# LoRA and image-prompt cross-attention with top-2 routed expert feed-forward

A Trainium2 kernel in raw Bass, and a series of changes to it. Each change is traced through the code, then its result is given.

The kernel runs cross-attention over 16 batches of 256 tokens, adds the residual, normalises again and routes each token to two of eight experts. Every engine has its own stream with one body per batch; work on batch b-1's routing and batch b+1's queries and keys is woven into batch b's attention. Activation writes the high fp16 halves, Vector or Pool the low halves, PE multiplies into eight PSUM banks, and Pool scatters finished rows to rows_dram by indirect DMA. After the last batch the engines run an expert feed-forward over the scattered rows. In these bodies order between engines comes from counting semaphores whose targets, but for a few constants, are linear in b.

## The inputs

The reference program's inputs, by name, type and shape:

~~~text
x: float32 [16, 256, 256]
ctx_768: float32 [16, 77, 192]
L0_xattn_Wq: float32 [256, 1024]
L0_xattn_Wk: float32 [192, 1024]
L0_xattn_Wv: float32 [192, 1024]
L0_xattn_Wo: float32 [1024, 256]
L0_xattn_bo: float32 [256]
L0_xattn_q_down: float32 [256, 32]
L0_xattn_q_up: float32 [32, 1024]
L0_xattn_q_alpha: float32 [1]
L0_xattn_k_down: float32 [192, 32]
L0_xattn_k_up: float32 [32, 1024]
L0_xattn_k_alpha: float32 [1]
L0_xattn_v_down: float32 [192, 32]
L0_xattn_v_up: float32 [32, 1024]
L0_xattn_v_alpha: float32 [1]
L0_xattn_o_down: float32 [1024, 32]
L0_xattn_o_up: float32 [32, 256]
L0_xattn_o_alpha: float32 [1]
L0_xattn_Wk_ipa: float32 [192, 1024]
L0_xattn_Wv_ipa: float32 [192, 1024]
L0_ffn_gate_w: float32 [256, 8]
L0_ffn_w1: float32 [8, 256, 512]
L0_ffn_w2: float32 [8, 512, 256]
~~~

## The kernel

This version passes the check below. Parts that the changes do not touch are left out, as marked.

~~~python
from contextlib import ExitStack
import concourse.bass as bass
from concourse import mybir
F32 = mybir.dt.float32
F16 = mybir.dt.float16
U32 = mybir.dt.uint32
I32 = mybir.dt.int32
ALU = mybir.AluOpType
ACT = mybir.ActivationFunctionType
AX = mybir.AxisListType.X
P = 128
BATCH, SEQ, DM = 16, 256, 256
HEADS, DH = 16, 64
ID = HEADS * DH
CD, CTX, IPA = 192, 77, 4
ORG = CTX - IPA
RANK = 32
EXPERTS, DFF = 8, 512
PAIRS = HEADS // 2
KD = DM // P
CDR = CD - P
TILES = BATCH * SEQ // P
TPB = SEQ // P
KEYS = HEADS * CTX
WSCALE = 64.0
PSCALE = 64.0
LN_EPS = 1e-5
HPB = 4
FW = 1024
TOKENS = BATCH * SEQ
TOPK = 2
FT = DFF // P
RT = 256
SUB = RT // P
NT = (TOPK * TOKENS + EXPERTS * (RT - 1)) // RT
REGION = TOKENS + RT
ROW = 2 * DM + 8 + 8
META = 2 * DM
UNROLL = 4
def build(nc, x, ctx_t, wq, wk, wv, wo, bo, q_down_t, q_up, q_alpha, k_down_t, k_up, k_alpha,
          v_down_t, v_up, v_alpha, o_down_t, o_up, o_alpha, wk_ipa, wv_ipa, gate_w, ffn_w, out):
    stack = ExitStack()
    with stack:
        def sb(name, shape, dt):
            return stack.enter_context(nc.sbuf_tensor(name, shape, dt))
        def sem(name):
            return stack.enter_context(nc.semaphore(name))
# ... lines 48 to 79 left out
        cstage = (ot_s[:].rearrange("p a m n -> p (a m n)").bitcast(F32),
                  ffnw[:].rearrange("p a e n -> p (a e n)")[:, 28672:28672 + 2 * BATCH * CTX].bitcast(F32))
        stats = prob_flat[:, 0:6 * TILES].rearrange("p (t s) -> p t s", s=6)
        ln_tmp = prob_flat[:, 6 * TILES:12 * TILES].rearrange("p (s t) -> p s t", s=6)
        early = ffnw[:, :, :, :].rearrange("p a e n -> p (a e n)")
        kipaw = early[:, 0:4096].rearrange("p (a k n) -> p a k n", a=2, k=KD)
        vipaw = early[:, 4096:8192].rearrange("p (a k n) -> p a k n", a=2, k=KD)
        vipa_s = early[0:BATCH * IPA, 8192:8192 + 2 * ID].rearrange("p (a n) -> p a n", a=2)
        lora = early[0:RANK, 10240:10240 + 2 * 9216].bitcast(F32)
        ups = {"q": lora[:, 0:1024], "k": lora[:, 1024:2048], "v": lora[:, 2048:3072], "o": lora[:, 3072:3328]}
        downs = {"q": lora[:, 3328:3584], "k": lora[:, 3584:3776], "v": lora[:, 3776:3968],
                 "o": lora[:, 3968:4992]}
        hold = sb("hold", [P, 1], F32)
        hold_p = sb("hold_p", [P, 2], F32)
        minus_half = sb("minus_half", [P, TPB], F32)
        eps = sb("eps", [P, TPB], F32)
        minus_one = sb("minus_one", [P, TPB], F32)
        ident_h = sb("ident_h", [P, P], F16)
        before = sb("before", [P, P], F16)
        ones = sb("ones", [P, P], F16)
        ln2 = sb("ln2", [P, TPB, 2], F32)
        ln2_s = sb("ln2_s", [P, 3, TPB], F32)
        st2 = sb("st2", [P, TPB, 6], F32)
        x2n = sb("x2n", [P, TPB, DM], F32)
        x2t = sb("x2t", [P, KD, SEQ], F32)
        row_words = sb("row_words", [P, TPB, ROW // 2], I32)
        row = row_words[:].bitcast(F16)
        tok = sb("tok", [P, TILES], I32)
        top = sb("top", [P, TPB, EXPERTS], F32)
        top_i = sb("top_i", [P, TPB, EXPERTS], U32)
        gap = sb("gap", [P, TPB], F32)
        gap_exp = sb("gap_exp", [P, TPB], F32)
        w_sum = sb("w_sum", [P, TPB], F32)
        w_a = sb("w_a", [P, TPB], F32)
        picks = sb("picks", [P, TOPK, TPB, EXPERTS], F16)
        place = sb("place", [P, TPB, EXPERTS], F32)
        picked = sb("picked", [P, TOPK, TPB, EXPERTS], F32)
        slot_i = sb("slot_i", [P, TOPK, TPB], I32)
        next_row = sb("next_row", [P, EXPERTS], F32)
        counts = sb("counts", [P, EXPERTS], F32)
# ... lines 120 to 130 left out
        ps = stack.enter_context(nc.psum_tensor("ps", [P, 8, 512], F32))
        ps_s, ps_a, ps_b = ps[:, 0:3, :], ps[:, 3:6, :], ps[:, 6:8, :]
        rows_dram = nc.dram_tensor("rows_dram", (EXPERTS * REGION + RT, ROW // 2), I32, kind="Internal").ap()
        vipa_dram = nc.dram_tensor("vipa_dram", (BATCH, IPA, 2, ID), F16, kind="Internal").ap()
# ... lines 135 to 236 left out
        POOL_JOBS = [2, 4, 5]
        SLOTS = 4
# ... lines 239 to 243 left out
        def job_parts(j):
            if j in ("q", "o"):
                return [(P, 0, 2048)]
            return [(P, 0, 1024), (CDR, 1024, 2048)]
        def dst_flat(j, part):
            return job_dst[j][:, part].rearrange("p k n -> p (k n)")
        xg_words = prob[:].rearrange("p t n -> p (t n)").bitcast(I32)[:, 0:UNROLL * SUB * ROW // 2].rearrange(
# ... lines 251 to 270 left out
        def probs_bank(k):
            return ps[:, (0, 1, 2, 3, 7, 0, 1, 2)[k], :]
        def queries_bank(k):
            return ps[:, (6, 7, 4, 6)[k], :]
        def keys_bank(k):
            return ps[:, 5 + k, :]
        def values_bank(k):
            return ps[:, (7, 4)[k], :]
        def scores_bank(half, m):
            return ps[:, 2 * half + m // 4, m % 4 * CTX:(m % 4 + 1) * CTX]
        def heads_bank(k):
            return ps[:, 4 + k, :]
# ... lines 283 to 304 left out
        def ffn_sp(sp):
            fill_up(sp, range(0, EXPERTS, 2))
            sp.wait_ge(tab_done, 2)
            sp.wait_ge(scattered, 16 + 16 * TOPK * TILES)
            sp.wait_ge(pad_in, 16 * EXPERTS)
            def load(t, slot):
# ... lines 311 to 313 left out
            def step(t, j):
                if isinstance(t, int) and t + UNROLL >= NT:
                    return
                sp.wait_ge(wt_done, 2 * t + 2)
                load(t + UNROLL, j % UNROLL)
# ... lines 319 to 323 left out
        def ffn_pool(pool):
            pool.wait_ge(acc_in, 16 * BATCH)
            pool.wait_ge(tab_done, 2)
            def step(t, j):
                p = j % 2
                started = not (isinstance(t, int) and t < 3)
                before_expert = pool.value_load(adds_before[:, bass.ds(t, 1)], min_val=1, max_val=16 * SUB * NT
                                                ) if started else 16 * SUB
                pool.wait_ge(y_done, t + 1)
                if not (isinstance(t, int) and t < 2):
                    pool.wait_ge(added[p], landed_before(t, j, 2))
                if not (isinstance(t, int) and t < 1):
                    pool.wait_ge(held, t)
                    pool.wait_ge(added[1 - p], before_expert)
                pool.tensor_tensor(hold_p[:, 1:2], zero8[:, 0:1], zero8[:, 1:2], ALU.add).then_inc(held, 1)
                for c in range(SUB):
                    pool.indirect_dma_start(
                        out_rows, bass.IndirectOffsetOnAxis(ap=token_of[:, j % UNROLL, c:c + 1], axis=0),
                        y_sb[:, j % UNROLL, c, :], None, bounds_check=TOKENS - 1, oob_is_err=False,
                        compute_op=ALU.add).then_inc(added[p], 16)
            run_tiles(pool, step)
# ... lines 345 to 348 left out
        def ffn_pe(pe, product):
            def weights_of(t):
                return pe.value_load(table[0:1, 1, bass.ds(t, 1)], min_val=0, max_val=EXPERTS - 1)
            def transposes(t, j):
                pe.wait_ge(tile_in[j % UNROLL], 16 * (t // UNROLL + 1) if isinstance(t, int) else tile_wait(t, j))
                if not (isinstance(t, int) and t < 2):
                    pe.wait_ge(tx_copied, t - 1)
# ... lines 356 to 388 left out
            def step(t, j):
                if not (isinstance(t, int) and t + 2 >= NT):
                    transposes(t + 2, j + 2)
                if not (isinstance(t, int) and t + 1 >= NT):
                    hidden(t + 1, j + 1)
                down(t, j)
            pe.wait_ge(fw_split, 2 * EXPERTS)
            pe.wait_ge(tab_done, 1)
            transposes(0, 0)
# ... lines 398 to 400 left out
        def ffn_act(act):
            def hidden(t, j):
                for half in (0, 1):
                    act.wait_ge(h_mm, 2 * t + half + 1)
                    if not (isinstance(t, int) and t < 1):
                        act.wait_ge(h_split, 2 * t - 1 + half)
                    act.activation(h32[:, half, :], h_ps(j, half), ACT.Silu, scale=1 / WSCALE).then_inc(silu_done, 1)
                    act.wait_ge(silu_done, 2 * t + half + 1)
                    if not (isinstance(t, int) and t < 2):
                        act.wait_ge(y_mm, t - 1)
                    act.activation(hs[:, j % 2, 0, 2 * half:2 * half + 2, :].rearrange("p f n -> p (f n)"),
                                   h32[:, half, :], ACT.Copy).then_inc(h_hi, 1)
            def step(t, j):
                if not (isinstance(t, int) and t + 1 >= NT):
                    hidden(t + 1, j + 1)
# ... lines 416 to 418 left out
        def ffn_dve(dve):
# ... lines 420 to 425 left out
            step_tab(dve.tensor_tensor(counts[:], next_row[:], reg0[:], ALU.subtract))
            dve.wait_ge(row_lo, BATCH + 1)
            step_tab(dve.tensor_tensor(ge, counts[:].unsqueeze(2).to_broadcast([P, EXPERTS, TOKENS // RT]),
                                       steps_of[:].unsqueeze(1).to_broadcast([P, EXPERTS, TOKENS // RT]), ALU.is_gt))
# ... lines 430 to 462 left out
            def low(t, j):
                for half in (0, 1):
                    dve.wait_ge(h_hi, 2 * t + half + 1)
                    dve.tensor_tensor(hs[:, j % 2, 1, 2 * half:2 * half + 2, :].rearrange("p f n -> p (f n)"),
                                      h32[:, half, :],
                                      hs[:, j % 2, 0, 2 * half:2 * half + 2, :].rearrange("p f n -> p (f n)"),
                                      ALU.subtract).then_inc(h_split, 1)
            def result(t, j):
                dve.wait_ge(y_mm, t + 1)
# ... lines 472 to 476 left out
            def step(t, j):
                if not (isinstance(t, int) and t + 2 >= NT):
                    rows_in(t + 2, j + 2)
                if not (isinstance(t, int) and t + 1 >= NT):
                    low(t + 1, j + 1)
                meta_in(t, j)
                result(t, j)
# ... lines 484 to 489 left out
        def _(sp):
# ... lines 491 to 496 left out
            def load_job(n):
# ... lines 498 to 500 left out
                if j in ("q", "o"):
# ... lines 502 to 504 left out
                    for c in (0, 1):
                        ks = slice(c * nk // 2, (c + 1) * nk // 2)
                        sp.dma_start(dst[:, ks], src[:, ks]).then_inc(pst_in[slot], 16)
                else:
                    sp.dma_start(stage[slot][:, 0:ID], job_src[j][0:P, :]).then_inc(pst_in[slot], 16)
                    sp.dma_start(stage[slot][0:CDR, ID:2 * ID], job_src[j][P:CD, :]).then_inc(pst_in[slot], 16)
# ... lines 511 to 526 left out
            load_x(3)
            sp.dma_start(bo_sb[:], bo.rearrange("(a n) -> a n", a=1).to_broadcast([P, DM])).then_inc(misc_in, 16)
            sp.dma_start(gate_f[:], gate_w.rearrange("(k p) e -> p k e", p=P)).then_inc(misc_in, 16)
            load_job(4)
            load_job(5)
            sp.wait_ge(ipa_split, 4)
            sp.dma_start(vipa_dram.rearrange("b i a n -> (b i) a n"), vipa_s).then_inc(vipa_out, 16)
            sp.wait_ge(vipa_out, 16)
            sp.wait_ge(zeroed, 1)
            sp.dma_start(v_s[ORG:CTX, :, :], vipa_dram[0]).then_inc(vipa_in, 16)
            def store_x1(b):
                sp.wait_ge(x1_done, b + 1)
                sp.dma_start(out_rows[bass.ds(b * SEQ, SEQ), :].rearrange("(t p) d -> p t d", p=P),
                             x_sb[:, bass.ds(b * TPB, TPB), :]).then_inc(acc_in, 16)
            def body(b, first, last):
                if not first:
                    sp.wait_ge(fw_split, b)
                else:
                    sp.wait_ge(ipa_split, 4)
                sp.dma_start(wstage[:], ffn_w[b]).then_inc(fw_in, 16)
                if not first:
                    store_x1(b - 1)
                if not last:
                    sp.wait_ge(pv_mm, 4 * b + 4)
                    sp.dma_start(v_s[ORG:CTX, :, :], vipa_dram[bass.ds(b + 1, 1)].rearrange("a i h n -> (a i) h n")
                                 ).then_inc(vipa_in, 16)
            body(0, True, False)
            with sp.Fori(1, BATCH - 1) as b:
                body(b, False, False)
            body(BATCH - 1, False, True)
            store_x1(BATCH - 1)
            ffn_sp(sp)
        @block.gpsimd
        def _(pool):
            pool.memset(ident[:], 0.0).then_inc(consts, 1)
            pool.iota(iota8[:], [[1, EXPERTS]], base=0, channel_multiplier=0,
                      allow_small_or_imprecise_dtypes=True).then_inc(consts, 1)
            pool.wait_ge(consts, 2)
            pool.affine_select(out=ident[:], in_=ident[:], compare_op=ALU.not_equal, fill=1.0, base=0,
                               pattern=[[-1, P]], channel_multiplier=1).then_inc(consts, 1)
            pool.memset(row_words[:], 0).then_inc(pad_made, 1)
            pool.wait_ge(pad_made, 1)
            pool.iota(row_words[:, :, META // 2:META // 2 + 1], [[0, SUB], [0, 1]], base=TOKENS,
                      channel_multiplier=0).then_inc(pad_made, 1)
            pool.wait_ge(pad_made, 2)
            pool.dma_start(rows_dram[EXPERTS * REGION:EXPERTS * REGION + RT, :].rearrange("(c p) n -> p c n", p=P),
                           row_words[:]).then_inc(scattered, 16)
            pool.memset(ident_h[:], 0.0).then_inc(consts2, 1)
            pool.memset(before[:], 0.0).then_inc(consts2, 1)
            pool.memset(ones[:], 1.0).then_inc(consts2, 1)
            pool.iota(next_row[:], [[REGION, EXPERTS]], base=0, channel_multiplier=0,
                      allow_small_or_imprecise_dtypes=True).then_inc(consts2, 1)
            pool.memset(zero8[:], 0.0).then_inc(consts2, 1)
            pool.iota(tok[:], [[P, TILES]], base=0, channel_multiplier=1).then_inc(consts2, 1)
            pool.iota(reg0[:], [[REGION, EXPERTS]], base=0, channel_multiplier=0,
                      allow_small_or_imprecise_dtypes=True).then_inc(consts2, 1)
            pool.iota(steps_of[:], [[RT, TOKENS // RT]], base=0, channel_multiplier=0,
                      allow_small_or_imprecise_dtypes=True).then_inc(consts2, 1)
            pool.iota(tnum[:], [[1, NT]], base=0, channel_multiplier=0,
                      allow_small_or_imprecise_dtypes=True).then_inc(consts2, 1)
            pool.wait_ge(consts2, 9)
            pool.affine_select(out=ident_h[:], in_=ident_h[:], compare_op=ALU.not_equal, fill=1.0, base=0,
# ... lines 589 to 607 left out
            def shift(b, t):
                pool.wait_ge(mx_done, 2 * b + t + 1)
                for v, w, n in keys(t):
                    last = pool.tensor_tensor(v, v, mx[:, t, w, :].unsqueeze(2).to_broadcast([P, HEADS, n]),
                                              ALU.subtract)
                last.then_inc(shifted, 1)
            def normalise(b, t):
                pool.wait_ge(rc_done, 2 * b + t + 1)
                for v, w, n in keys(t):
                    last = pool.tensor_tensor(v, v, rc[:, t, w, :].unsqueeze(2).to_broadcast([P, HEADS, n]),
                                              ALU.mult)
                last.then_inc(p_ready, 1)
            def rstd_2(b):
                pool.wait_ge(consts2, 14)
                pool.wait_ge(ag2_done, b + 1)
                pool.tensor_tensor(ln2_s[:, 0, :], ln2[:, :, 1], eps[:], ALU.add).then_inc(var2, 1)
                pool.tensor_tensor(ln2_s[:, 1, :], ln2[:, :, 0], minus_one[:], ALU.mult)
                pool.wait_ge(var2, 2 * b + 1)
                pool.tensor_tensor(ln2_s[:, 2, :], ln2_s[:, 0, :], minus_half[:], ALU.pow).then_inc(var2, 1)
                pool.wait_ge(var2, 2 * b + 2)
                pool.tensor_tensor(ln2_s[:, 1, :], ln2_s[:, 1, :], ln2_s[:, 2, :], ALU.mult).then_inc(rstd2, 1)
            def row_low(b):
                pool.wait_ge(row_hi, b + 1)
                pool.tensor_tensor(row[:, :, DM:2 * DM], x2n[:], row[:, :, 0:DM], ALU.subtract).then_inc(row_lo, 1)
            def router_gap(b):
                pool.wait_ge(top_done, b + 1)
                pool.tensor_tensor(gap[:], top[:, :, 1], top[:, :, 0], ALU.subtract).then_inc(gap_done, 1)
            def weigh_picks(b):
                meta = row[:, :, META:META + 8].bitcast(F32)
                pool.wait_ge(scattered, 64 * b + 16)
                pool.wait_ge(picks_done, b + 1)
                pool.wait_ge(gap_expd, b + 1)
                pool.tensor_tensor(w_sum[:], gap_exp[:], minus_one[:], ALU.subtract).then_inc(weigh, 1)
                pool.tensor_copy(meta[:, :, 1], top_i[:, :, 0])
                pool.tensor_copy(row[:, :, META:META + 8].bitcast(I32)[:, :, 0], tok[:, bass.ds(b * TPB, TPB)])
                pool.wait_ge(weigh, 3 * b + 1)
                pool.tensor_tensor(w_a[:], w_sum[:], minus_one[:], ALU.pow).then_inc(weigh, 1)
                pool.wait_ge(weigh, 3 * b + 2)
                pool.tensor_tensor(meta[:, :, 3], w_a[:], gap_exp[:], ALU.mult).then_inc(weigh, 1)
                pool.wait_ge(weigh, 3 * b + 3)
                pool.tensor_tensor(meta[:, :, 2], w_a[:], meta[:, :, 3], ALU.subtract).then_inc(row_meta, 1)
            def scatter(b):
                pool.wait_ge(slots, b + 2)
                pool.wait_ge(row_meta, b + 1)
                pool.wait_ge(row_lo, b + 2)
                pool.tensor_tensor(hold_p[:, 0:1], zero8[:, 0:1], zero8[:, 1:2], ALU.add)
                for pick in range(TOPK):
                    for t in range(TPB):
                        pool.indirect_dma_start(
                            rows_dram, bass.IndirectOffsetOnAxis(ap=slot_i[:, pick, t:t + 1], axis=0),
                            row_words[:, t, :], None).then_inc(scattered, 16)
            def body(b):
                first, settled = isinstance(b, int) and b == 0, not (isinstance(b, int) and b < 2)
                shift(b, 0)
                shift(b, 1)
                normalise(b, 0)
                if not first:
                    rstd_2(b - 1)
                normalise(b, 1)
                if settled:
                    scatter(b - 2)
                pool.wait_ge(fw_hi, b + 1)
                fw = [ffnw[:, part, bass.ds(b, 1), :].rearrange("p e n -> p (e n)") for part in (0, 1)]
                pool.tensor_tensor(fw[1], wstage[:], fw[0], ALU.subtract).then_inc(fw_split, 1)
                if not first:
                    router_gap(b - 1)
                pool.wait_ge(xn_done, b + 1)
                xb = x_sb[:, bass.ds(b * TPB, TPB), :]
                pool.tensor_tensor(xb, xb, bo_sb[:].unsqueeze(1).to_broadcast([P, TPB, DM]), ALU.add
                                   ).then_inc(bo_added, 1)
                if not first:
                    row_low(b - 1)
                    weigh_picks(b - 1)
            pool.wait_ge(misc_in, 32)
            body(0)
            body(1)
            with pool.Fori(2, BATCH) as b:
                body(b)
            scatter(BATCH - 2)
            pool.wait_ge(fw_split, BATCH)
            pool.memset(pad_rows, 0).then_inc(pad_made, 1)
            pool.iota(earlier, [[16 * SUB, (NT + 1) // 2], [16 * SUB, 2]], base=-16 * SUB, channel_multiplier=0,
                      allow_small_or_imprecise_dtypes=True).then_inc(pad_made, 1)
            pool.wait_ge(pad_made, 4)
            pool.iota(pad_rows[:, :, META // 2:META // 2 + 1], [[0, SUB], [0, 1]], base=TOKENS,
                      channel_multiplier=0).then_inc(pad_made, 1)
            rstd_2(BATCH - 1)
            router_gap(BATCH - 1)
            row_low(BATCH - 1)
            weigh_picks(BATCH - 1)
            scatter(BATCH - 1)
            ffn_pool(pool)
        def ipa_k_hi(act):
            act.wait_ge(ipa_mm, 1)
            act.activation(kipa_s[:, 0].rearrange("p m b i -> p (m b i)"), ps_s[:, 0, :], ACT.Copy,
                           scale=1 / WSCALE).then_inc(ipa_hi, 1)
        def ipa_v_hi(act):
            act.wait_ge(ipa_mm, 2)
            act.activation(vipa_s[:, 0, :], ps_s[0:BATCH * IPA, 1:3, :].rearrange("p c n -> p (c n)"), ACT.Copy,
                           scale=1 / WSCALE).then_inc(ipa_hi, 1)
        @block.scalar
        def _(act):
            def split_job(n):
                j, slot = jobs[n], n % SLOTS
                if j in lora_jobs:
                    act.wait_ge(lora_add, 4 * lora_jobs.index(j) + 4)
                else:
                    act.wait_ge(pst_in[slot], 32 * (n // SLOTS + 1))
                scale = WSCALE
                if n in POOL_JOBS:
                    for rows, lo, hi in job_parts(j):
                        last = act.activation(stage[slot][0:rows, lo:hi], stage[slot][0:rows, lo:hi], ACT.Copy,
                                              scale=WSCALE)
                    last.then_inc(w_scaled, 1)
                    act.wait_ge(w_scaled, POOL_JOBS.index(n) + 1)
                    scale = 1.0
                for rows, lo, hi in job_parts(j):
                    last = act.activation(dst_flat(j, 0)[0:rows, lo:hi], stage[slot][0:rows, lo:hi], ACT.Copy,
                                          scale=scale)
                last.then_inc(w_hi, 1)
            def hi_of(dst, src, scale, ready, n, done):
                act.wait_ge(ready, n)
                act.activation(dst, src, ACT.Copy, scale=scale).then_inc(done, 1)
            def normalise_x(b):
                for t in range(TPB):
                    tile = b * TPB + t
                    last = act.activation(
                        xn[:, t, :], x_sb[:, bass.ds(tile, 1), :].rearrange("p t d -> p (t d)"), ACT.Identity,
                        bias=ln_mean[:, bass.ds(tile, 1)], scale=ln_rstd[:, bass.ds(tile, 1)])
                last.then_inc(xn_done, 1)
            def xt(b):
                hi_of(xt_s[:, 0].rearrange("p k n -> p (k n)"), x_bank, 1.0, xt_mm, b + 1, xt_hi)
            def q(b, k):
                hi_of(q_s[:, 0, 2 * k:2 * k + 2, :].rearrange("p m n -> p (m n)"), queries_bank(k),
                      1 / WSCALE, q_mm, 4 * b + k + 1, q_hi)
# ... lines 743 to 756 left out
            def copy_scores(b, t):
                act.wait_ge(s_mm, 2 * b + t + 1)
                heads = prob[:, t, :].rearrange("p (c m two j) -> p two c m j", c=2, m=4, two=2)
                for half in (0, 1):
                    last = act.activation(heads[:, half],
                                          ps[:, 2 * half:2 * half + 2, 0:4 * CTX].rearrange("p c (m j) -> p c m j",
                                                                                            m=4), ACT.Copy)
                last.then_inc(s_copied, 1)
            def exp(b, t):
                act.wait_ge(shifted, 2 * b + t + 1)
                act.activation(prob[:, t, :], prob[:, t, :], ACT.Exp, scale=DH ** -0.5).then_inc(exp_done, 1)
            def pt(b, k):
                t, h = k // 4, HPB * (k % 4)
                hi_of(pt_s[0:CTX, 0, h:h + HPB, t * P:t * P + P],
                      probs_bank(k)[0:CTX, :].rearrange("p (h n) -> p h n", h=HPB), PSCALE, t_mm, 8 * b + k + 1,
                      pt_hi)
            def ot(b, k):
                hi_of(ot_s[:, 0, 2 * k:2 * k + 2, :].rearrange("p m n -> p (m n)"), heads_bank(k),
                      1 / (PSCALE), pv_mm, 4 * b + k + 1, ot_hi)
            def normalise_2(b):
                act.wait_ge(rstd2, b + 1)
                for t in range(TPB):
                    last = act.activation(
                        x2n[:, t, :], x_sb[:, bass.ds(b * TPB + t, 1), :].rearrange("p t d -> p (t d)"), ACT.Identity,
                        bias=ln2_s[:, 1, t:t + 1], scale=ln2_s[:, 2, t:t + 1])
                last.then_inc(x2n_done, 1)
            def row_high(b):
                act.wait_ge(x2n_done, b + 1)
                act.wait_ge(scattered, 64 * b + 16)
                act.activation(row[:, :, 0:DM], x2n[:], ACT.Copy).then_inc(row_hi, 1)
            def x2t_copy(b):
                act.wait_ge(x2_mm, b + 1)
                act.activation(x2t[:].rearrange("p k n -> p (k n)"), x2_bank, ACT.Copy).then_inc(x2_copied, 1)
            def gap_e(b):
                act.wait_ge(gap_done, b + 1)
                act.activation(gap_exp[:], gap[:], ACT.Exp).then_inc(gap_expd, 1)
            def body(b, first, last, x_left):
                copy_scores(b, 0)
                if not last:
                    xt(b + 1)
                act.wait_ge(fw_in, 16 * b + 16)
                act.activation(wstage[:], wstage[:], ACT.Copy, scale=WSCALE).then_inc(fw_scaled, 1)
                act.wait_ge(fw_scaled, b + 1)
                act.activation(ffnw[:, 0, bass.ds(b, 1), :].rearrange("p e n -> p (e n)"), wstage[:], ACT.Copy
                               ).then_inc(fw_hi, 1)
                copy_scores(b, 1)
                exp(b, 0)
                if x_left:
                    normalise_x(b + 2)
                if not last:
                    q(b + 1, 0)
                    q(b + 1, 1)
                exp(b, 1)
                if not last:
                    q(b + 1, 2)
                    q(b + 1, 3)
                v(b, 0)
                if first:
                    act.wait_ge(pt_zeroed, 1)
                pt(b, 0)
                pt(b, 1)
                v(b, 1)
                if not first:
                    normalise_2(b - 1)
                pt(b, 2)
                pt(b, 3)
                if not last:
                    k_(b + 1, 0)
                pt(b, 4)
                pt(b, 5)
                if not last:
                    k_(b + 1, 1)
                    put_kipa(b + 1)
                if not first:
                    x2t_copy(b - 1)
                pt(b, 6)
                pt(b, 7)
                for k in range(4):
                    ot(b, k)
                if not first:
                    row_high(b - 1)
                    gap_e(b - 1)
            split_job(0)
            split_job(1)
            for kk, rows in enumerate((P, CDR)):
                act.wait_ge(ctx_in[kk], 16)
                act.activation(ctx_s[0:rows, 0, kk, :], cstage[kk][0:rows, 0:BATCH * CTX], ACT.Copy).then_inc(c_hi, 1)
            split_job(2)
            split_job(3)
            split_job(4)
            act.wait_ge(ln_var, 1)
            act.activation(ln_std[:], ln_tmp[:, 5, :], ACT.Sqrt).then_inc(ln_sqrt, 1)
            act.wait_ge(ln_ready, 1)
            normalise_x(0)
            xt(0)
            q(0, 0)
            q(0, 1)
            q(0, 2)
# ... lines 855 to 860 left out
            ipa_v_hi(act)
            act.wait_ge(ipa_split, 4)
            put_kipa(0)
            normalise_x(1)
            body(0, True, False, True)
            with act.Fori(1, BATCH - 2) as b:
                body(b, False, False, True)
            body(BATCH - 2, False, False, False)
            body(BATCH - 1, False, True, False)
            normalise_2(BATCH - 1)
            row_high(BATCH - 1)
# ... lines 872 to 875 left out
        def _(dve):
# ... lines 877 to 881 left out
            def layer_stats(n):
# ... lines 883 to 894 left out
                dve.scalar_tensor_tensor(out=ln_mean[:], in0=ln_mean[:], scalar=-1.0, in1=ln_rstd[:], op0=ALU.mult,
                                         op1=ALU.mult).then_inc(ln_ready, 1)
            def lo_of(dst, src, scale, hi, ready, n, done):
                dve.wait_ge(ready, n)
                dve.scalar_tensor_tensor(out=dst, in0=src, scalar=scale, in1=hi, op0=ALU.mult, op1=ALU.subtract
                                         ).then_inc(done, 1)
            def scale_down(n):
                dve.wait_ge(lora_in[n], 48)
                dve.tensor_scalar(downs[lora_jobs[n]], downs[lora_jobs[n]], alphas[:, n:n + 1], 1.0 / RANK, ALU.mult,
                                  ALU.mult).then_inc(downs_ok, 1)
            def job_adds(n, between=None):
                j, slot = jobs[n], n % SLOTS
                dve.wait_ge(pst_in[slot], 32 * (n // SLOTS + 1))
                li = lora_jobs.index(j)
                for u in range(4):
                    rows = P if u < 2 or j in ("q", "o") else CDR
                    dve.wait_ge(lora_mm, 4 * li + u + 1)
                    piece = stage[slot][0:rows, u * 512:u * 512 + 512]
                    dve.tensor_tensor(piece, ps_s[0:rows, (4 * li + u) % 3, :], piece, ALU.add
                                      ).then_inc(lora_add, 1)
                    if between:
                        between(u)
# ... lines 917 to 924 left out
            dve.memset(hold[:], 0.0).then_inc(slots, 1)
            dve.memset(gap[:], 0.0).then_inc(row_lo, 1)
            for w in (wk_s, wv_s, kipaw, vipaw, ctx_s):
                for part in (0, 1):
                    last = dve.memset(w[CDR:P, part, 1, :].bitcast(F32), 0.0)
            last.then_inc(rows_zeroed, 1)
            def bn(first, count):
                for t in range(first, first + count):
                    if t % 8 == 0:
                        dve.wait_ge(x_in[t // 8], 16)
                    dve.bn_stats(stats[:, t, :], x_sb[:, t, :]).then_inc(st_done, 1)
            def xt(b):
                lo_of(xt_s[:, 1].rearrange("p k n -> p (k n)"), x_bank, 1.0,
                      xt_s[:, 0].rearrange("p k n -> p (k n)"), xt_hi, b + 1, xt_split)
            def q(b, k):
                lo_of(q_s[:, 1, 2 * k:2 * k + 2, :].rearrange("p m n -> p (m n)"), queries_bank(k), 1 / WSCALE,
                      q_s[:, 0, 2 * k:2 * k + 2, :].rearrange("p m n -> p (m n)"), q_hi, 4 * b + k + 1, q_split)
# ... lines 942 to 959 left out
            def sums(b, t):
                dve.wait_ge(exp_done, 2 * b + t + 1)
                for vw, w in keys(t):
                    last = dve.tensor_reduce(sm[:, t, w, :], vw, AX, ALU.add)
                last.then_inc(sum_done, 1)
                dve.wait_ge(sum_done, 2 * b + t + 1)
                dve.reciprocal(rc[:, t], sm[:, t]).then_inc(rc_done, 1)
            def pt(b, k):
                t, h = k // 4, HPB * (k % 4)
                lo_of(pt_s[0:CTX, 1, h:h + HPB, t * P:t * P + P],
                      probs_bank(k)[0:CTX, :].rearrange("p (h n) -> p h n", h=HPB), PSCALE,
                      pt_s[0:CTX, 0, h:h + HPB, t * P:t * P + P], pt_hi, 8 * b + k + 1, pt_split)
            def ot(b, k):
                lo_of(ot_s[:, 1, 2 * k:2 * k + 2, :].rearrange("p m n -> p (m n)"), heads_bank(k),
                      1 / (PSCALE), ot_s[:, 0, 2 * k:2 * k + 2, :].rearrange("p m n -> p (m n)"), ot_hi,
                      4 * b + k + 1, ot_split)
# ... lines 976 to 995 left out
                def step(self, ins):
                    self.n += 1
                    ins.then_inc(route, 1)
                    dve.wait_ge(route, self.b * self.per + self.n)
            ROUTE = 3
            def pick_experts(b):
                c = Chain(b, ROUTE)
                dve.wait_ge(lg_mm, b + 1)
                dve.memset(hold[:], 0.0)
                logits = [router_bank[:, t * EXPERTS:(t + 1) * EXPERTS] for t in range(TPB)]
                for t in range(TPB):
                    last = dve.max(top[:, t, :], logits[t])
                last.then_inc(top_done, 1)
                dve.wait_ge(top_done, b + 1)
                dve.memset(hold[:], 0.0)
                for t in range(TPB):
                    last = dve.max_index(top_i[:, t, :], top[:, t, :], logits[t])
                c.step(last)
                shape = [P, TOPK, TPB, EXPERTS]
                dve.tensor_tensor(
                    picks[:], iota8[:].unsqueeze(1).unsqueeze(1).to_broadcast(shape),
                    top_i[:, :, 0:TOPK].rearrange("p t k -> p k t").unsqueeze(3).to_broadcast(shape), ALU.is_equal
                ).then_inc(picks_done, 1)
                return c
            def place_rows(b, c):
                dve.wait_ge(rank_mm, b + 1)
                rank = rank_bank[:, 0:TPB * EXPERTS].rearrange("p (t e) -> p t e", t=TPB)
                c.step(dve.tensor_tensor(place[:], rank, next_row[:].unsqueeze(1).to_broadcast([P, TPB, EXPERTS]),
                                         ALU.add))
                dve.tensor_tensor(next_row[:], rank_bank[:, TPB * EXPERTS:(TPB + 1) * EXPERTS], next_row[:], ALU.add)
                c.step(dve.tensor_tensor(
                    picked[:], picks[:], place[:].unsqueeze(1).to_broadcast([P, TOPK, TPB, EXPERTS]), ALU.mult))
                dve.wait_ge(scattered, 64 * b + 16)
                with nc.allow_low_precision(reason="whole numbers below 2 ** 24"):
                    dve.tensor_reduce(slot_i[:].rearrange("p k t -> p (k t)"),
                                      picked[:].rearrange("p k t e -> p (k t) e"), AX, ALU.add).then_inc(slots, 1)
                assert c.n == ROUTE, c.n
            def body(b, first, last):
                maxima(b, 0)
                if not last:
                    xt(b + 1)
                maxima(b, 1)
                sums(b, 0)
                if not last:
                    q(b + 1, 0)
                if not first:
                    residual(b - 1)
                if not last:
                    q(b + 1, 1)
                sums(b, 1)
                if not last:
                    q(b + 1, 2)
                    q(b + 1, 3)
                v(b, 0)
                pt(b, 0)
                pt(b, 1)
                v(b, 1)
                pt(b, 2)
                pt(b, 3)
                if not last:
                    k_(b + 1, 0)
                pt(b, 4)
                pt(b, 5)
                if not last:
                    k_(b + 1, 1)
                pt(b, 6)
                pt(b, 7)
                if not first:
                    chain = pick_experts(b - 1)
                ot(b, 0)
                if not first:
                    place_rows(b - 1, chain)
                for k in range(1, 4):
                    ot(b, k)
            scale_down(0)
            scale_down(1)
            job_adds(0)
            scale_down(2)
            job_lo(0)
            job_adds(1, lambda u: bn(2 * u, 2))
            scale_down(3)
            job_lo(1)
            for kk, rows in enumerate((P, CDR)):
                lo_of(ctx_s[0:rows, 1, kk, :], cstage[kk][0:rows, 0:BATCH * CTX], 1.0, ctx_s[0:rows, 0, kk, :],
                      c_hi, kk + 1, c_split)
            job_adds(3, lambda u: bn(8 + 4 * u, 4))
            job_lo(3)
            job_adds(5, lambda u: bn(24 + 2 * u, 2))
            dve.wait_ge(st_done, TILES)
# ... lines 1085 to 1091 left out
            dve.scalar_tensor_tensor(
                out=kipa_s[:, 1].rearrange("p m b i -> p (m b i)"), in0=ps_s[:, 0, :], scalar=1 / WSCALE,
                in1=kipa_s[:, 0].rearrange("p m b i -> p (m b i)"), op0=ALU.mult, op1=ALU.subtract
            ).then_inc(ipa_split, 2)
            dve.wait_ge(ipa_hi, 2)
            dve.scalar_tensor_tensor(
                out=vipa_s[:, 1, :], in0=ps_s[0:BATCH * IPA, 1:3, :].rearrange("p c n -> p (c n)"),
                scalar=1 / WSCALE, in1=vipa_s[:, 0, :], op0=ALU.mult, op1=ALU.subtract
            ).then_inc(ipa_split, 2)
            body(0, True, False)
            with dve.Fori(1, BATCH - 1) as b:
                body(b, False, False)
            body(BATCH - 1, False, True)
            residual(BATCH - 1)
            place_rows(BATCH - 1, pick_experts(BATCH - 1))
            ffn_dve(dve)
        THREE = ((0, 0), (0, 1), (1, 0))
        @block.tensor
        def _(pe):
# ... lines 1111 to 1139 left out
            def queries(b, k):
# ... lines 1141 to 1144 left out
                last.then_inc(q_mm, 1)
            def context(part, kk, b):
                return ctx_s[:, part, kk, bass.ds(b * ORG, ORG)]
            def new_keys(b, k):
# ... lines 1149 to 1221 left out
            last.then_inc(ipa_mm, 1)
            pe.wait_ge(ipa_split, 4)
            def transpose_2(b):
                pe.wait_ge(x2n_done, b + 1)
# ... lines 1226 to 1238 left out
            def rank(b):
# ... lines 1240 to 1250 left out
                last.then_inc(rank_mm, 1)
            def body(b, first, last):
                if not first:
                    pe.wait_ge(slots, b)
                scores(b, 0)
                if not last:
                    if not first:
                        pe.wait_ge(ot_split, 4 * b - 3)
                    transpose_x(b + 1)
                if not first:
                    project(b - 1, 0)
                scores(b, 1)
                if not first:
                    project(b - 1, 1)
                if not last:
                    pe.wait_ge(xt_split, b + 2)
                    queries(b + 1, 0)
                    queries(b + 1, 1)
                    queries(b + 1, 2)
                    pe.wait_ge(q_split, 4 * b + 5)
                    queries(b + 1, 3)
                    pe.wait_ge(q_split, 4 * b + 6)
                if first:
                    pe.wait_ge(w_split, 3)
                new_values(b, 0)
                pe.wait_ge(s_copied, 2 * b + 2)
                transpose_probs(b, 0)
                transpose_probs(b, 1)
                if not last:
                    pe.wait_ge(q_split, 4 * b + 7)
                new_values(b, 1)
                transpose_probs(b, 2)
                transpose_probs(b, 3)
                if not last:
                    new_keys(b + 1, 0)
                pe.wait_ge(v_split, 2 * b + 1)
                transpose_probs(b, 4)
                pe.wait_ge(pt_split, 8 * b + 1)
                transpose_probs(b, 5)
                if not last:
                    pe.wait_ge(q_split, 4 * b + 8)
                    new_keys(b + 1, 1)
                pe.wait_ge(v_split, 2 * b + 2)
                if not first:
                    transpose_2(b - 1)
                for k in (6, 7):
                    pe.wait_ge(pt_split, 8 * b + k - 4)
                    transpose_probs(b, k)
                pe.wait_ge(pt_split, 8 * b + 4)
                if not first:
                    router(b - 1)
                pe.wait_ge(vipa_in, 16 * b + 16)
                if first:
                    pe.wait_ge(w_split_p, 3)
                for k in range(4):
                    pe.wait_ge(pt_split, 8 * b + 5 + k)
                    if k in (1, 2) and not last:
                        pe.wait_ge(k_split, 2 * b + 2 + k)
                    attend(b, k)
                    if k == 1 and not first:
                        rank(b - 1)
# ... lines 1312 to 1321 left out
def kernel(**inputs):
# ... lines 1323 to 1341 left out
    for name, a in laid.items():
        a = _np.ascontiguousarray(a)
        arrays[f"in_{name}"] = a
        args[name] = nc.dram_tensor(f"in_{name}", a.shape, mybir.dt.from_np(a.dtype), kind="ExternalInput").ap()
    args["out"] = nc.dram_tensor("out_x", (BATCH, SEQ, DM), F32, kind="ExternalOutput").ap()
# ... lines 1347 to 1349 left out
~~~

## The check

Each version is built for the chip and then run in the instruction-level simulator with its race detector on. The run must end, and the outputs must be finite and agree with the reference within bounds. A version can fail by a data race (a PSUM bank conflict among them), a semaphore race, a deadlock, NaN or inf, wrong values, a read of memory that it has not written, or a refusal by the build. The simulator fills memory that was never written with NaN and refuses most reads of bytes that still belong to an earlier tile.

## Change 1, to the kernel above

~~~diff
--- before.py
+++ after.py
@@ -100,7 +100,7 @@
         ln2 = sb("ln2", [P, TPB, 2], F32)
         ln2_s = sb("ln2_s", [P, 3, TPB], F32)
         st2 = sb("st2", [P, TPB, 6], F32)
-        x2n = sb("x2n", [P, TPB, DM], F32)
+        x2n = xn
         x2t = sb("x2t", [P, KD, SEQ], F32)
         row_words = sb("row_words", [P, TPB, ROW // 2], I32)
         row = row_words[:].bitcast(F16)
@@ -651,39 +651,39 @@
                 pool.wait_ge(row_meta, b + 1)
                 pool.wait_ge(row_lo, b + 2)
                 pool.tensor_tensor(hold_p[:, 0:1], zero8[:, 0:1], zero8[:, 1:2], ALU.add)
-                for pick in range(TOPK):
-                    for t in range(TPB):
-                        pool.indirect_dma_start(
-                            rows_dram, bass.IndirectOffsetOnAxis(ap=slot_i[:, pick, t:t + 1], axis=0),
-                            row_words[:, t, :], None).then_inc(scattered, 16)
-            def body(b):
-                first, settled = isinstance(b, int) and b == 0, not (isinstance(b, int) and b < 2)
+                scatter_pick(0)
+            def scatter_pick(pick):
+                for t in range(TPB):
+                    pool.indirect_dma_start(
+                        rows_dram, bass.IndirectOffsetOnAxis(ap=slot_i[:, pick, t:t + 1], axis=0),
+                        row_words[:, t, :], None).then_inc(scattered, 16)
+            def body(b, first, last):
                 shift(b, 0)
                 shift(b, 1)
                 normalise(b, 0)
                 if not first:
                     rstd_2(b - 1)
                 normalise(b, 1)
-                if settled:
-                    scatter(b - 2)
-                pool.wait_ge(fw_hi, b + 1)
-                fw = [ffnw[:, part, bass.ds(b, 1), :].rearrange("p e n -> p (e n)") for part in (0, 1)]
-                pool.tensor_tensor(fw[1], wstage[:], fw[0], ALU.subtract).then_inc(fw_split, 1)
-                if not first:
-                    router_gap(b - 1)
+                if not first:
+                    row_low(b - 1)
                 pool.wait_ge(xn_done, b + 1)
                 xb = x_sb[:, bass.ds(b * TPB, TPB), :]
                 pool.tensor_tensor(xb, xb, bo_sb[:].unsqueeze(1).to_broadcast([P, TPB, DM]), ALU.add
                                    ).then_inc(bo_added, 1)
                 if not first:
-                    row_low(b - 1)
+                    router_gap(b - 1)
+                pool.wait_ge(fw_hi, b + 1)
+                fw = [ffnw[:, part, bass.ds(b, 1), :].rearrange("p e n -> p (e n)") for part in (0, 1)]
+                pool.tensor_tensor(fw[1], wstage[:], fw[0], ALU.subtract).then_inc(fw_split, 1)
+                if not first:
                     weigh_picks(b - 1)
+                    scatter(b - 1)
+                    scatter_pick(1)
             pool.wait_ge(misc_in, 32)
-            body(0)
-            body(1)
-            with pool.Fori(2, BATCH) as b:
-                body(b)
-            scatter(BATCH - 2)
+            body(0, True, False)
+            with pool.Fori(1, BATCH - 1) as b:
+                body(b, False, False)
+            body(BATCH - 1, False, True)
             pool.wait_ge(fw_split, BATCH)
             pool.memset(pad_rows, 0).then_inc(pad_made, 1)
             pool.iota(earlier, [[16 * SUB, (NT + 1) // 2], [16 * SUB, 2]], base=-16 * SUB, channel_multiplier=0,
@@ -692,10 +692,11 @@
             pool.iota(pad_rows[:, :, META // 2:META // 2 + 1], [[0, SUB], [0, 1]], base=TOKENS,
                       channel_multiplier=0).then_inc(pad_made, 1)
             rstd_2(BATCH - 1)
+            row_low(BATCH - 1)
             router_gap(BATCH - 1)
-            row_low(BATCH - 1)
             weigh_picks(BATCH - 1)
             scatter(BATCH - 1)
+            scatter_pick(1)
             ffn_pool(pool)
         def ipa_k_hi(act):
             act.wait_ge(ipa_mm, 1)
@@ -794,15 +795,8 @@
                 copy_scores(b, 0)
                 if not last:
                     xt(b + 1)
-                act.wait_ge(fw_in, 16 * b + 16)
-                act.activation(wstage[:], wstage[:], ACT.Copy, scale=WSCALE).then_inc(fw_scaled, 1)
-                act.wait_ge(fw_scaled, b + 1)
-                act.activation(ffnw[:, 0, bass.ds(b, 1), :].rearrange("p e n -> p (e n)"), wstage[:], ACT.Copy
-                               ).then_inc(fw_hi, 1)
                 copy_scores(b, 1)
                 exp(b, 0)
-                if x_left:
-                    normalise_x(b + 2)
                 if not last:
                     q(b + 1, 0)
                     q(b + 1, 1)
@@ -831,11 +825,22 @@
                     x2t_copy(b - 1)
                 pt(b, 6)
                 pt(b, 7)
-                for k in range(4):
-                    ot(b, k)
                 if not first:
                     row_high(b - 1)
+                act.wait_ge(fw_in, 16 * b + 16)
+                act.activation(wstage[:], wstage[:], ACT.Copy, scale=WSCALE).then_inc(fw_scaled, 1)
+                act.wait_ge(fw_scaled, b + 1)
+                act.activation(ffnw[:, 0, bass.ds(b, 1), :].rearrange("p e n -> p (e n)"), wstage[:], ACT.Copy
+                               ).then_inc(fw_hi, 1)
+                ot(b, 0)
+                ot(b, 1)
+                if not first:
                     gap_e(b - 1)
+                if x_left:
+                    act.wait_ge(row_lo, b + 1)
+                    normalise_x(b + 2)
+                ot(b, 2)
+                ot(b, 3)
             split_job(0)
             split_job(1)
             for kk, rows in enumerate((P, CDR)):
@@ -1025,7 +1030,6 @@
                 dve.tensor_tensor(next_row[:], rank_bank[:, TPB * EXPERTS:(TPB + 1) * EXPERTS], next_row[:], ALU.add)
                 c.step(dve.tensor_tensor(
                     picked[:], picks[:], place[:].unsqueeze(1).to_broadcast([P, TOPK, TPB, EXPERTS]), ALU.mult))
-                dve.wait_ge(scattered, 64 * b + 16)
                 with nc.allow_low_precision(reason="whole numbers below 2 ** 24"):
                     dve.tensor_reduce(slot_i[:].rearrange("p k t -> p (k t)"),
                                       picked[:].rearrange("p k t e -> p (k t) e"), AX, ALU.add).then_inc(slots, 1)
~~~

The change makes x2n the same buffer as xn, reorders the Pool and Activation loop bodies so that each batch is scattered one iteration earlier, and drops the wait on scattered in place_rows. Two things are to be checked: whether every reader of xn and x2n finishes before normalise_x or normalise_2 overwrites the buffer, and whether slot_i is rewritten only after the earlier scatters have read it.

In Activation's body, xt for batch b+1 waits for xt_mm at b+2, so transpose_x has read xn before normalise_2 for b-1 overwrites it. x2t_copy for b-1 then waits for x2_mm at b, behind transpose_2. row_lo starts at 1 from the memset of gap, so `act.wait_ge(row_lo, b + 1)` needs row_low for b-1, which itself waits for row_hi from row_high. All three x2n readers are finished when normalise_x for b+2 writes. In body 15 and after the loop normalise_2 replaces an older x2n; Pool raises its rstd2 only after a scatter waited on row_lo for that older row_low.

scattered receives 16 for the pad rows and 64 per batch. row_high for b-1 waits for 64(b-1)+16, every scatter through b-2. Activation's ot(b, 0) follows, and Vector's waits for ot_hi at 4b+1 before place_rows rewrites slot_i. After the loop, row_high directly follows normalise_2 and waits for 976; batch 15's logits need x2t, copied behind it in the lines left out, and pick_experts waits for lg_mm at 16. Scatter for b-1, now at the end of Pool's body(b), waits for slots at b+1 from Vector's body(b), which needs nothing that Pool issues after it.

Verdict: it passes the check.

Result: the version passed the check.

## Change 2, to the kernel above

~~~diff
--- before.py
+++ after.py
@@ -540,16 +540,14 @@
                              x_sb[:, bass.ds(b * TPB, TPB), :]).then_inc(acc_in, 16)
             def body(b, first, last):
                 if not first:
-                    sp.wait_ge(fw_split, b)
-                else:
-                    sp.wait_ge(ipa_split, 4)
-                sp.dma_start(wstage[:], ffn_w[b]).then_inc(fw_in, 16)
-                if not first:
                     store_x1(b - 1)
                 if not last:
+                    sp.wait_ge(fw_split, b + 1)
+                    sp.dma_start(wstage[:], ffn_w[bass.ds(b + 1, 1)].rearrange("a p n -> (a p) n")).then_inc(fw_in, 16)
                     sp.wait_ge(pv_mm, 4 * b + 4)
                     sp.dma_start(v_s[ORG:CTX, :, :], vipa_dram[bass.ds(b + 1, 1)].rearrange("a i h n -> (a i) h n")
                                  ).then_inc(vipa_in, 16)
+            sp.dma_start(wstage[:], ffn_w[0]).then_inc(fw_in, 16)
             body(0, True, False)
             with sp.Fori(1, BATCH - 1) as b:
                 body(b, False, False)
@@ -651,31 +649,33 @@
                 pool.wait_ge(row_meta, b + 1)
                 pool.wait_ge(row_lo, b + 2)
                 pool.tensor_tensor(hold_p[:, 0:1], zero8[:, 0:1], zero8[:, 1:2], ALU.add)
-                for pick in range(TOPK):
-                    for t in range(TPB):
-                        pool.indirect_dma_start(
-                            rows_dram, bass.IndirectOffsetOnAxis(ap=slot_i[:, pick, t:t + 1], axis=0),
-                            row_words[:, t, :], None).then_inc(scattered, 16)
+                scatter_pick(0)
+            def scatter_pick(pick):
+                for t in range(TPB):
+                    pool.indirect_dma_start(
+                        rows_dram, bass.IndirectOffsetOnAxis(ap=slot_i[:, pick, t:t + 1], axis=0),
+                        row_words[:, t, :], None).then_inc(scattered, 16)
             def body(b):
                 first, settled = isinstance(b, int) and b == 0, not (isinstance(b, int) and b < 2)
                 shift(b, 0)
+                if settled:
+                    scatter(b - 2)
                 shift(b, 1)
                 normalise(b, 0)
+                if settled:
+                    scatter_pick(1)
                 if not first:
                     rstd_2(b - 1)
                 normalise(b, 1)
-                if settled:
-                    scatter(b - 2)
                 pool.wait_ge(fw_hi, b + 1)
                 fw = [ffnw[:, part, bass.ds(b, 1), :].rearrange("p e n -> p (e n)") for part in (0, 1)]
                 pool.tensor_tensor(fw[1], wstage[:], fw[0], ALU.subtract).then_inc(fw_split, 1)
-                if not first:
-                    router_gap(b - 1)
                 pool.wait_ge(xn_done, b + 1)
                 xb = x_sb[:, bass.ds(b * TPB, TPB), :]
                 pool.tensor_tensor(xb, xb, bo_sb[:].unsqueeze(1).to_broadcast([P, TPB, DM]), ALU.add
                                    ).then_inc(bo_added, 1)
                 if not first:
+                    router_gap(b - 1)
                     row_low(b - 1)
                     weigh_picks(b - 1)
             pool.wait_ge(misc_in, 32)
@@ -684,6 +684,7 @@
             with pool.Fori(2, BATCH) as b:
                 body(b)
             scatter(BATCH - 2)
+            scatter_pick(1)
             pool.wait_ge(fw_split, BATCH)
             pool.memset(pad_rows, 0).then_inc(pad_made, 1)
             pool.iota(earlier, [[16 * SUB, (NT + 1) // 2], [16 * SUB, 2]], base=-16 * SUB, channel_multiplier=0,
@@ -696,6 +697,7 @@
             row_low(BATCH - 1)
             weigh_picks(BATCH - 1)
             scatter(BATCH - 1)
+            scatter_pick(1)
             ffn_pool(pool)
         def ipa_k_hi(act):
             act.wait_ge(ipa_mm, 1)
@@ -831,11 +833,13 @@
                     x2t_copy(b - 1)
                 pt(b, 6)
                 pt(b, 7)
-                for k in range(4):
+                if not first:
+                    row_high(b - 1)
+                ot(b, 0)
+                if not first:
+                    gap_e(b - 1)
+                for k in range(1, 4):
                     ot(b, k)
-                if not first:
-                    row_high(b - 1)
-                    gap_e(b - 1)
             split_job(0)
             split_job(1)
             for kk, rows in enumerate((P, CDR)):
@@ -1038,10 +1042,9 @@
                 sums(b, 0)
                 if not last:
                     q(b + 1, 0)
+                    q(b + 1, 1)
                 if not first:
                     residual(b - 1)
-                if not last:
-                    q(b + 1, 1)
                 sums(b, 1)
                 if not last:
                     q(b + 1, 2)
~~~

The change loads wstage one batch ahead, issues each scatter in two halves earlier in the Pool body, and moves row_high, gap_e, router_gap and residual within their loops. Two things are to be checked: whether each load into wstage follows the last read of the bytes it replaces, and whether nothing that q(b + 1, 1) waits for depends on residual(b - 1), which now follows it.

SP passes `sp.wait_ge(ipa_split, 4)` before `sp.dma_start(wstage[:], ffn_w[0])`, the count body(0) asked for. Batch b's bytes in wstage are read by Activation's two activations, the second raising fw_hi to b+1, then by Pool's subtract, which waits for that and raises fw_split to b+1. The load for b+1 waits for this value, so every read is over, and the loads give each batch its fw_in of 16b+16. Pool's subtract needs no attend of batch b, so SP's later wait on pv_mm closes no circle.

Vector's q(b + 1, 1) waits for q_hi at 4b+6, which Activation raises after q_mm at 4b+6; Activation first needs residual's results in normalise_2, behind its four q calls. On PE three queries calls stand in a row with no wait between them in the body, and the kernel above already ran q(b + 1, 0) ahead of residual, so PE reaches them without it. q(b + 1, 2) still follows residual, so q_split at 4b+7 covers it; before that wait new_values and transpose_probs write banks 7, 0 and 1, which queries and scores already fill in this body ahead of residual. Both scatter halves remain: 16 + 64 × 16 = 1040, ffn_sp's count.

Verdict: it passes the check.

Result: the version passed the check.

## Change 3, on top of change 1

~~~diff
--- before.py
+++ after.py
@@ -100,7 +100,7 @@
         ln2 = sb("ln2", [P, TPB, 2], F32)
         ln2_s = sb("ln2_s", [P, 3, TPB], F32)
         st2 = sb("st2", [P, TPB, 6], F32)
-        x2n = xn
+        x2n = sb("x2n", [P, TPB, DM], F32)
         x2t = sb("x2t", [P, KD, SEQ], F32)
         row_words = sb("row_words", [P, TPB, ROW // 2], I32)
         row = row_words[:].bitcast(F16)
@@ -1067,10 +1067,11 @@
                 if not first:
                     chain = pick_experts(b - 1)
                 ot(b, 0)
+                ot(b, 1)
                 if not first:
                     place_rows(b - 1, chain)
-                for k in range(1, 4):
-                    ot(b, k)
+                ot(b, 2)
+                ot(b, 3)
             scale_down(0)
             scale_down(1)
             job_adds(0)
~~~

The change gives x2n its own buffer again and moves ot(b, 1) ahead of place_rows(b - 1) in the Vector loop body. Two things are to be checked: whether ot(b, 1) can complete without anything that place_rows(b - 1) signals through slots, and whether rank_bank and slot_i are still ordered against their other users when place_rows reads the one and writes the other.

Vector's ot(b, 1) waits for ot_hi at 4b+2, and Activation's ot(b, 1) for pv_mm at 4b+2, which belongs to attend with k = 1. PE issues that attend ahead of rank, behind waits on slots at b, pt_split at 8b+6 and k_split at 2b+3. place_rows for b-1 takes slots from b to b+1, and, in the lines printed, only scatter for b-1 and the head of PE's next body ask for that value. Activation's row_high needs scatters through b-2, which asked for slots at b. So ot(b, 1) completes without place_rows.

place_rows waits for rank_mm at b, and its slots increment follows both reads of rank_bank; PE's next body begins by waiting for b+1. Until then PE issues attend for k = 2 and 3, whose pt_split and k_split waits Vector satisfies before pick_experts in either order. row_high's wait for 64(b-1)+16 stands before Activation's ot(b, 0), so Vector writes slot_i after its earlier readers. With its own buffer, x2n is no longer touched by normalise_x.

Verdict: it passes the check.

Result: the version passed the check.

## Change 4, on top of change 3

~~~diff
--- before.py
+++ after.py
@@ -100,7 +100,7 @@
         ln2 = sb("ln2", [P, TPB, 2], F32)
         ln2_s = sb("ln2_s", [P, 3, TPB], F32)
         st2 = sb("st2", [P, TPB, 6], F32)
-        x2n = sb("x2n", [P, TPB, DM], F32)
+        x2n = xn
         x2t = sb("x2t", [P, KD, SEQ], F32)
         row_words = sb("row_words", [P, TPB, ROW // 2], I32)
         row = row_words[:].bitcast(F16)
~~~

The change removes the separate x2n allocation and makes x2n a second name for xn, leaving every instruction and wait in place. Two things are to be checked: whether normalise_2(b - 1) writes only after transpose_x(b + 1) has read xn, and whether the wait on row_lo before normalise_x(b + 2) puts that write after row_low, row_high and transpose_2 have read x2n.

For b up to 14, xn holds batch b+1 when Activation's body(b) begins, written by normalise_x one body earlier or, for b = 0, before the loop. In that body xt waits for xt_mm at b+2 before it copies x_bank, the output of transpose_x. normalise_2 for b-1 stands behind this wait in the same stream, so its write to the buffer follows PE's read of xn.

row_lo is 1 after the memset of gap and gains one per row_low, so `act.wait_ge(row_lo, b + 1)` means that row_low for b-1 is complete. row_low waited for row_hi at b, which row_high raises on completion. x2t_copy, also ahead of that line, waited for x2_mm at b, after transpose_2. All three reads of x2n are over before normalise_x for b+2 writes; at b = 0 the target is 1 and no x2n exists.

Body 15 and the tail overwrite an older x2n directly. normalise_2 for 14 needs rstd2 at 15, and Pool issues that rstd_2 after scatter for 13 waited for row_lo at 15, which is row_low for 13; the tail repeats this one higher.

Verdict: it passes the check.

Result: the version passed the check.

## Change 5, on top of change 3

~~~diff
--- before.py
+++ after.py
@@ -100,7 +100,7 @@
         ln2 = sb("ln2", [P, TPB, 2], F32)
         ln2_s = sb("ln2_s", [P, 3, TPB], F32)
         st2 = sb("st2", [P, TPB, 6], F32)
-        x2n = sb("x2n", [P, TPB, DM], F32)
+        x2n = xn
         x2t = sb("x2t", [P, KD, SEQ], F32)
         row_words = sb("row_words", [P, TPB, ROW // 2], I32)
         row = row_words[:].bitcast(F16)
@@ -1030,6 +1030,7 @@
                 dve.tensor_tensor(next_row[:], rank_bank[:, TPB * EXPERTS:(TPB + 1) * EXPERTS], next_row[:], ALU.add)
                 c.step(dve.tensor_tensor(
                     picked[:], picks[:], place[:].unsqueeze(1).to_broadcast([P, TOPK, TPB, EXPERTS]), ALU.mult))
+                dve.wait_ge(scattered, 64 * b + 16)
                 with nc.allow_low_precision(reason="whole numbers below 2 ** 24"):
                     dve.tensor_reduce(slot_i[:].rearrange("p k t -> p (k t)"),
                                       picked[:].rearrange("p k t e -> p (k t) e"), AX, ALU.add).then_inc(slots, 1)
~~~

The change makes x2n a second name for xn and puts a wait on scattered before the write of slot_i in place_rows. Two things are to be checked: whether the existing waits keep the writes of normalise_x and normalise_2 apart from all reads of the shared buffer, and whether the scatters counted by the scattered wait can all complete before the slots increment that follows it.

Two writers on Activation now share one buffer. normalise_2 for b-1 comes after xt for b+1, whose wait for xt_mm at b+2 shows that transpose_x has read xn. normalise_x for b+2 comes after x2t_copy, which waited for x2_mm at b, and after `act.wait_ge(row_lo, b + 1)`. With one count from the memset of gap, that value includes row_low for b-1, which had waited for row_high. Past batch 15's normalise_x, each normalise_2 waits for an rstd2 that Pool raises only after a scatter waited for the preceding row_low. Every read is fenced.

place_rows for b waits for 64b+16: 16 from the pad rows and 64 from each of batches 0 to b-1. scatter for b-1 needs slots at b+1, row_meta at b and row_lo at b+1, all produced in body(b), while place_rows for b runs in Vector's body(b+1), or after the loop for b = 15, and then raises slots to b+2. Scatters for b need that increment, so none can fill the count early; the Trainium skill (DMA: Bandwidth & Descriptors) says the full increment means landed data. The wait is always met.

Verdict: it passes the check.

Result: the version passed the check.
